# A change to a kernel

A Trainium2 kernel in raw Bass. Each change is traced through the code before it is run; then its result is given, and at the end why.

## The inputs

From the reference program:

~~~python
kernel_name = 'mk_pixart_resid_d1_seqx_r2_c351b1'
~~~

The reference program's inputs, by name, type and shape:

~~~text
x: float32 [8, 512, 512]
ctx_1024: float32 [8, 512, 512]
condB_pt: float32 [8]
_lenS2: int32 [8]
L0_xcond_W_a: float32 [512, 512]
L0_xcond_W_c: float32 [512, 1024]
L0_ffn_slot_init: float32 [64, 512]
L0_ffn_w1: float32 [1024, 256]
L0_ffn_b1: float32 [256]
L0_ffn_w2: float32 [256, 64]
L0_ffn_b2: float32 [64]
L0_ffn_tau: float32 [1]
L0_ffn_Wih: float32 [1536, 512]
L0_ffn_Whh: float32 [1536, 512]
L0_ffn_bih: float32 [1536]
L0_ffn_bhh: float32 [1536]
L0_ffn_wq: float32 [512, 128]
L0_ffn_bq: float32 [128]
L0_ffn_wk: float32 [512, 128]
L0_ffn_bk: float32 [128]
L0_ffn_wv: float32 [512, 512]
L0_ffn_bv: float32 [512]
L0_ffn_ln_g: float32 [512]
L0_ffn_ln_b: float32 [512]
L0_ffn_wvp: float32 [512, 512]
L0_ffn_bvp: float32 [512]
L0_ffn_wo: float32 [512, 512]
L0_ffn_bo: float32 [512]
~~~

## The kernel

This version passes the check below. Parts that the changes do not touch are left out, as marked.

~~~python
from contextlib import ExitStack
import concourse.bass as bass
from concourse import mybir
import numpy as np
F32, F32R, I32 = mybir.dt.float32, mybir.dt.float32r, mybir.dt.int32
ALU, ACT, AX = mybir.AluOpType, mybir.ActivationFunctionType, mybir.AxisListType
P = 128
NB, T, D = 8, 512, 512
KC = D // P
TPB = T // P
NT = NB * TPB
NPAIR = NB // 2
NS, TOPK = 64, 8
DQ, DH = D // 4, D // 2
HC = DH // P
GC = 3 * KC
REACH = 16.0
DEV = 128.0
WIN = 34
UNI, WS = WIN, WIN + 2
WG = 3
NG = -(-NB // WG)
WP = WG * WS
MASKED = 1.0e30
EPS = 1e-5
VECS = (("b1", HC), ("bih", GC), ("bhh", GC), ("bq", 1), ("bk", 1), ("ln_g", KC), ("ln_b", KC), ("bvp", KC), ("b2", 1))
SLOTS = NB * NS
# ... lines 28 to 38 left out
EB = NB - 2
EP, EN, LN = EB // 2, EB * NS, (NB - EB) * NS
def wait(eng, sem, value):
    if value > 0:
        eng.wait_ge(sem, value)
def live(t, lo=0, hi=NT):
    return lo <= t < hi
def program(nc, d):
# ... lines 47 to 49 left out
    cursor = {}
    def region(name, start):
        cursor[name] = start
    def place(name, shape, dt, where):
        size = int(np.prod(shape[1:])) * 4
        at = cursor[where]
        cursor[where] = -(-(at + size) // 32) * 32
        return nc.alloc_sbuf_tensor_at(name, shape, dt, offset=at)
# ... lines 58 to 65 left out
    assert cursor["early_x"] <= cursor["x"]
    region("a1", cursor["x"])
    GW_hi = place("GW_hi", [P, KC, WS + D], F32R, "a1")
    GW_lo = place("GW_lo", [P, KC, WS + D], F32R, "a1")
    EW3 = place("EW3", [WP, NB, D], F32R, "a1")
    G_hi = place("G_hi", [P, KC, NB * WS], F32R, "a1")
    G_lo = place("G_lo", [P, KC, NB * WS], F32R, "a1")
    region("b1", cursor["x"])
    WihT = place("WihT", [P, KC, 3 * D], F32, "b1")
    Wv = place("Wv", [P, KC, D], F32, "b1")
    Wq = place("Wq", [P, KC, DQ], F32, "b1")
# ... lines 77 to 82 stand in the diff
    al_hi = place("al_hi", [P, 2, TPB, P], F32R, "c1")
    al_lo = place("al_lo", [P, 2, TPB, P], F32R, "c1")
    assert cursor["c1"] <= cursor["x"] + KC * 3 * D * 4 + 4096
    a2_start = max(cursor["a1"], cursor["b1"])
    region("a2", a2_start)
    xhT_hi = place("xhT_hi", [P, KC, T], F32R, "a2")
    xhT_lo = place("xhT_lo", [P, KC, T], F32R, "a2")
    SnT = place("SnT", [P, KC, SLOTS], F32, "a2")
    xh = place("xh", [P, D], F32, "a2")
    th = place("th", [P, D], F32, "a2")
    early_end = cursor["a2"]
    h1T = place("h1T", [P, HC, T], F32, "a2")
# ... lines 95 to 116 left out
    V = place("V", [P, NPAIR, D], F32, "b2")
# ... lines 118 to 123 left out
    atT = place("atT", [P, NPAIR, P], F32, "b3")
    yn = place("yn", [P, 2, D], F32, "b3")
    bpb = place("bpb", [P, D], F32, "b3")
    assert cursor["b3"] <= at_of("xT")
    region("b4", at_of("xh"))
    ynT = place("ynT", [P, 2, KC, P], F32, "b4")
    region("b4", at_of("xh"))
    ynT_lo = place("ynT_lo", [P, 2, KC, P], F32R, "b4")
    region("b5", at_of("xT"))
    gr = place("gr", [P, 2, SLOTS], F32, "b5")
    gz = place("gz", [P, 2, SLOTS], F32, "b5")
    gn = place("gn", [P, 2, SLOTS], F32, "b5")
    gd = place("gd", [P, 2, SLOTS], F32, "b5")
    assert cursor["b5"] <= persist_start
    region("c5", at_of("xT"))
    Wp_hi = []
    for c in range(KC):
        region("c5", at_of("xT") + (2 * c + 1) * SLOTS * 4)
        Wp_hi.append(place(f"Wp_hi{c}", [P, D], F32R, "c5"))
    region("c3", at_of("h1T"))
# ... lines 144 to 149 stand in the diff
    siT = place("siT", [P, KC, SLOTS], F32, "keep")
    ghT = place("ghT", [P, GC, NS], F32, "keep")
    region("c6", cursor["keep"])
    Wp_lo = place("Wp_lo", [P, KC, D], F32R, "c6")
    Wp = place("Wp", [P, KC, D], F32, "keep")
    ident = place("ident", [P, P], F32, "keep")
    ones = place("ones", [P, P], F32, "keep")
    bvz = place("bvz", [P, KC, 32], F32, "keep")
    region("cm", cursor["keep"])
    cmean = place("cmean", [P, P], F32, "cm")
    wcs = place("wcs", [P, D], F32, "cm")
    A2_at = cursor["keep"]
    A2 = place("A2", [P, 2, TPB, 2 * NS], F32, "keep")
    slotT = place("slotT", [P, KC, NS], F32, "keep")
    w2s = place("w2s", [P, HC, NS], F32, "keep")
    rows = place("rows", [P, D], F32, "keep")
# ... lines 166 to 185 left out
    hb, slotmean, itau, brz = small("hb", HC), small("slotmean", KC), small("itau", 1), small("brz", GC)
# ... lines 187 to 191 left out
    b1, bih, bhh, bq, bk, lng, lnb, bvp, b2 = (vecs[:, a:a + n] for a, (_, n) in zip(starts, VECS))
# ... lines 193 to 200 left out
    wcl, rowi, gw = early("wcl", NG), early("rowi", NG, I32), early("gw", NG)
    gall = early("gall", TPB * NB)
    winrow = early("winrow", WS + NB)
    jrow, prow = winrow[:, 0:WS], winrow[:, WS:]
    lenf, rast, rend, rsf, anyv = (early(n, NB) for n in ("lenf", "rast", "rend", "rsf", "anyv"))
    leni, rsi, flag = early("leni", NB, I32), early("rsi", NB, I32), early("flag", 1, I32)
    flagf, vlo = early("flagf", 1), early("vlo", NB * WS)
# ... lines 208 to 216 left out
    region("gh", persist_start)
    ghs = place("ghs", [P, GC // 2, P], F32, "gh")
    OST = 8
    region("c2", A2_at)
    ost += [place(f"ost{i}", [P, D], F32, "c2") for i in (2, 3)]
    for i in range(4):
        region("c7", at_of("xT") + 2 * i * SLOTS * 4)
        ost.append(place(f"ost{4 + i}", [P, D], F32, "c7"))
    BANK = 512
    psum = ctx.enter_context(nc.psum_tensor("psum", [P, 8 * BANK], F32))
    banks = [psum[:, i * BANK:(i + 1) * BANK] for i in range(8)]
    H0, H1, trX, SI = banks[4:]
    HB = (H0, H1)
    LGT, LG = H1[:, 0:HT], H1[:, HT:]
    RING, TURN = (banks[2], banks[3], banks[1]), banks[0]
    ROWS31 = banks[1]
# ... lines 233 to 246 stand in the diff
    OA, OB = (banks[0], banks[2]), (banks[1], banks[3])
    OUT = [psum[:, (2 * w + 1) * BANK - HALF:(2 * w + 1) * BANK + HALF] for w in range(2)]
    AT = [OB[w][0:WP, HALF:HALF + P] for w in range(2)]
    def tile_x(t):
# ... lines 251 to 256 left out
    def S(name):
        if name not in sems:
            sems[name] = ctx.enter_context(nc.semaphore("s_" + name))
        return sems[name]
# ... lines 261 to 265 left out
    def mm3(pe, out, w_hi, w_lo, m_hi, m_lo, start, stop):
        pe.matmul(out, w_hi, m_hi, start=start, stop=False)
        pe.matmul(out, w_lo, m_hi, start=False, stop=False)
        return pe.matmul(out, w_hi, m_lo, start=False, stop=stop)
# ... lines 270 to 272 left out
    def chunks(name, lo=0, n=KC):
# ... lines 274 to 276 left out
    def _(sp):
# ... lines 278 to 326 left out
        for bb in range(WG):
            for k, part in enumerate((EW_hi, EW_hi, EW_lo)):
                lo = bb if bb else WG
                n = -(-(NB - lo) // WG)
                sp.dma_start(EW3[k * WS:(k + 1) * WS, lo:lo + WG * (n - 1) + 1:WG, :].bitcast(F32),
                             part[bb * WS:(bb + 1) * WS, lo // WG:lo // WG + n, :].bitcast(F32)).then_inc(S(f"ew3_{bb}"), 16)
        for t in range(6, NT):
            tile_loads(t)
        sp.wait_ge(S("cx"), NT)
# ... lines 336 to 340 left out
        sp.dma_start(Wv[:, :, :], chunks("wv")).then_inc(S("in_v"), 16)
        sp.dma_start(bvr[:, :], d["bv"].broadcast_to([P, D])).then_inc(S("in_v"), 16)
        sp.dma_start(blockmask[:, :], d["blockmask"]).then_inc(S("in_v"), 16)
# ... lines 344 to 346 left out
        for i in range(OST):
            sp.wait_ge(S(f"out{i}"), 16 * (NT // OST))
    @block.gpsimd
    def _(pool):
        done = [0]
        def link(ins):
            done[0] += 1
            ins.then_inc(S("scale"), 1)
            pool.wait_ge(S("scale"), done[0])
# ... lines 356 to 361 left out
        pool.affine_select(out=ident[:, :], in_=ident[:, :], compare_op=ALU.not_equal, fill=1.0, base=0,
                           pattern=[[-1, P]], channel_multiplier=1).then_inc(S("ident"), 1)
        pool.wait_ge(S("rowi"), 1)
        for g in range(NG):
            pool.indirect_dma_start(encw[:, g, :], None, d["enc"],
                                    bass.IndirectOffsetOnAxis(ap=rowi[0:WP, g:g + 1], axis=0)).then_inc(S("encw"), 16)
# ... lines 368 to 371 left out
        def scales1(t, n=2):
            pool.wait_ge(S("ag1"), t + n)
            c = slice(t % 4, t % 4 + n)
            wait(pool, S("sd1"), t // 2)
            link(pool.tensor_scalar(ve1[:, 0:n], mr1[:, c, 1], EPS, None, ALU.add))
            link(pool.tensor_tensor(rr1[:, c], ve1[:, 0:n], neghalf[:, 0:n], ALU.pow))
            pool.tensor_tensor(sd1[:, c], ve1[:, 0:n], rr1[:, c], ALU.mult).then_inc(S("sd1"), 1)
        def low_x(t):
            pool.wait_ge(S("hh"), t + 1)
            pool.tensor_tensor(hT_lo[:, t % 2, :, :], xT[:, t % 4, :, :], hT_hi[:, t % 2, :, :].bitcast(F32),
                               ALU.subtract).then_inc(S("hl"), 1)
        def residual(r):
            pool.wait_ge(S("th"), r + 1)
            pool.tensor_tensor(tile_x(r), tile_x(r), halves(th[:, :]), ALU.add).then_inc(S("x2"), 1)
        def scales2(r):
            pool.wait_ge(S("ag2"), r + 1)
            wait(pool, S("ms2"), r)
# ... lines 389 to 391 left out
            wait(pool, S("xn"), r)
            pool.tensor_scalar(nm2[:, :], mr2[:, 0:1], r2all[:, r:r + 1], -1.0, ALU.mult, ALU.mult).then_inc(S("nm2"), 1)
# ... lines 394 to 413 left out
        pool.tensor_tensor(wcs[:, :], wcs[:, :], Wc2_raw[:, 3, :], ALU.add).then_inc(S("wcs"), 1)
# ... lines 415 to 419 left out
        for s in range(NT):
# ... lines 421 to 424 left out
        for c in range(KC):
            pool.wait_ge(S("gn"), c + 1)
            wait(pool, S("snt"), c - 1)
            pool.tensor_tensor(gd[:, c % 2, 0:EN].rearrange("p (b s) -> p b s", s=NS), bc(slotT[:, c, :], EB, 1),
                               gn[:, c % 2, 0:EN].rearrange("p (b s) -> p b s", s=NS), ALU.subtract).then_inc(S("gd"), 1)
        def scales_y(g):
            pool.wait_ge(S("agb"), g + 1)
            link(pool.tensor_scalar(veb[:, :], mrb[:, 1:2], EPS, None, ALU.add))
# ... lines 433 to 439 stand in the diff
            pool.wait_ge(S("al_hi"), g + 1)
            pool.tensor_tensor(al_lo[:, g % 2, :, :], alT[:, TPB * g:TPB * (g + 1), :], al_hi[:, g % 2, :, :].bitcast(F32),
                               ALU.subtract).then_inc(S("al_lo"), 1)
        def low_slot_values(g):
            pool.wait_ge(S("sv_hi"), g + 1)
            pool.tensor_tensor(SV_lo[:, g, :], SV[:, g % 2, :], SV_hi[:, g, :].bitcast(F32), ALU.subtract).then_inc(S("sv_lo"), 1)
        def out(n):
            t = out_tile(n)
            pool.wait_ge(S("oa"), of_its_kind(n))
            pool.tensor_tensor(halves(ost[n % OST][:, :]), halves(ost[n % OST][:, :]), tile_x(t), ALU.add).then_inc(S("op"), 1)
        for c in range(KC):
            pool.wait_ge(S("wp"), KC + c + 1)
            pool.tensor_tensor(Wp_lo[:, c, :], Wp[:, c, :], Wp_hi[c][:, :].bitcast(F32), ALU.subtract).then_inc(S("wcs"), 1)
# ... lines 453 to 480 stand in the diff
        count = {}
        def link(ins, name):
            count[name] = count.get(name, 0) + 1
            ins.then_inc(S(name), 1)
            v.wait_ge(S(name), count[name])
        def stats1(t):
            v.wait_ge(S(f"x_in{t % 4}"), 16 * (t // 4 + 1))
            wait(v, S("ag1"), t)
            link(v.bn_stats(st1[:, :], tile_x(t)), "stat")
            wait(v, S("sd1"), (t - 4) // 2 + 1)
            v.bn_aggr(mr1[:, t % 4, :], st1[:, :]).then_inc(S("ag1"), 1)
        v.wait_ge(S("in_win"), 16 * 3)
        ast = wast[0:WP, :]
        link(v.tensor_scalar(ast, pw[0:WP, :], REACH, 0.0, ALU.subtract, ALU.max), "win")
        link(v.tensor_scalar(wsi[0:WP, :], ast, float(T - 1), None, ALU.min), "win")
        link(v.tensor_copy(wsf[0:WP, :], wsi[0:WP, :]), "win")
        link(v.tensor_scalar(widx[0:WP, :], wsf[0:WP, :], geo[:, 0:1], None, ALU.add), "win")
        link(v.tensor_scalar(wcl[0:WP, :], widx[0:WP, :], float(T - 1), None, ALU.min), "win")
        v.tensor_tensor(rowi[0:WP, :], wcl[0:WP, :], geo[:, 2:2 + NG], ALU.add).then_inc(S("rowi"), 1)
        link(v.tensor_tensor(wast[0:WP, :], widx[0:WP, :], pw[0:WP, :], ALU.subtract), "win")
        v.tensor_tensor(wcl[0:WP, :], wast[0:WP, :], wast[0:WP, :], ALU.mult).then_inc(S("dist"), 1)
# ... lines 502 to 504 left out
        v.tensor_copy(gall[:, :], gall[:, :]).then_inc(S("dist"), 1)
# ... lines 506 to 517 left out
        link(v.tensor_scalar(madd[:, :], vlo[:, :], 1.0, MASKED, ALU.subtract, ALU.mult), "win")
        link(v.memset(r3(madd[:, :])[:, :, UNI:WS], -MASKED), "win")
        link(v.tensor_scalar(r3(madd[:, :])[:, :, UNI:UNI + 1], bc(anyv[:, :], 1, 2), -MASKED, None, ALU.mult), "win")
        link(v.tensor_reduce(flagf[:, :], anyv[:, :], AX.X, ALU.add), "win")
        v.tensor_scalar(flag[:, :], flagf[:, :], -1.0, float(NB), ALU.mult, ALU.add).then_inc(S("flag"), 1)
        v.wait_ge(S("in_misc"), 16 * 5)
        link(v.scalar_tensor_tensor(itau[:, :], itau[:, :], -1.0, itau[:, :], ALU.mult, ALU.max), "rt")
        link(v.tensor_scalar(itau[:, :], itau[:, :], 0.1, None, ALU.add), "rt")
        link(v.reciprocal(itau[:, :], itau[:, :]), "rt")
        link(v.tensor_scalar(w2s[:, :, :], w2_raw[:, :, :], itau[:, :], None, ALU.mult), "rt")
        link(v.tensor_scalar(b2s[:, :], b2, itau[:, :], None, ALU.mult), "rt")
        link(v.tensor_reduce(slotmean[:, :], slotT[:, :, :], AX.X, ALU.add), "rt")
        v.tensor_scalar(slotmean[:, :], slotmean[:, :], 1.0 / NS, None, ALU.mult).then_inc(S("slotmean"), 1)
        v.wait_ge(S("flag"), 1)
        f = v.value_load(flag[0:1, 0:1], min_val=0, max_val=NB)
        for c in range(KC):
# ... lines 534 to 540 stand in the diff
                v.wait_ge(S("u_mm"), i + 1)
# ... lines 542 to 551 stand in the diff
            v.wait_ge(S("pre"), G_DONE + c + 1)
            src = banks[4 + c][:, 0:NB * WS]
            link(v.tensor_copy(G_hi[:, c, :], src), "g")
            v.tensor_tensor(G_lo[:, c, :], src, G_hi[:, c, :].bitcast(F32), ALU.subtract).then_inc(S("g_lo"), 1)
        stats1(1)
        v.wait_ge(S("pre"), WM_DONE)
        link(v.tensor_tensor(Wc2_raw[:, :, :], Wc2_raw[:, :, :], bc(banks[0], KC, 1), ALU.add), "split")
# ... lines 559 to 565 stand in the diff
            link(v.tensor_scalar(EW_hi[:, g, :], banks[4 + g][0:WP, :], gw[0:WP, g:g + 1], None, ALU.mult), "ew")
            link(v.scalar_tensor_tensor(EW_lo[:, g, :], banks[4 + g][0:WP, :], gw[0:WP, g:g + 1],
                                        EW_hi[:, g, :].bitcast(F32), ALU.mult, ALU.subtract), "ew")
        g3 = lambda a: a.rearrange("p (j s) -> p j s", s=NS)
        b3 = lambda a: a.rearrange("p (b s) -> p b s", s=NS)
        def gate_in(c, gate):
            dst, name = ((gr, "gr_in"), (gz, "gz_in"))[gate]
            wait(v, S("snt"), c - 1)
            v.wait_ge(S("gi"), 3 * c + gate + 1)
            v.tensor_tensor(b3(dst[:, c % 2, 0:EN]), b3(RING[gate][:, 0:EN]),
                            bc(ghT[:, gate * KC + c, :], EB, 1), ALU.add).then_inc(S(name), 1)
        def candidate_in(c):
            w = c % 2
            v.wait_ge(S("gr"), c + 1)
            link(v.scalar_tensor_tensor(b3(gn[:, w, 0:EN]), b3(gr[:, w, 0:EN]), 1.0, bc(ghT[:, 2 * KC + c, :], EB, 1),
                                        ALU.add, ALU.mult), "zl")
            v.wait_ge(S("gi"), 3 * c + 3)
            v.tensor_tensor(gn[:, w, 0:EN], RING[2][:, 0:EN], gn[:, w, 0:EN], ALU.add).then_inc(S("gn_in"), 1)
        def new_slots(c):
# ... lines 585 to 588 left out
            v.scalar_tensor_tensor(SnT[:, c, 0:EN], gz[:, w, 0:EN], 0.5, gn[:, w, 0:EN], ALU.mult, ALU.add).then_inc(S("snt"), 1)
        def extras(s):
# ... lines 591 to 594 left out
            if s == BIAS_STEP + 1:
                v.wait_ge(S("own"), OWN_ROW)
                v.tensor_tensor(rows[:, :], H0, rows[:, :], ALU.add).then_inc(S("bp"), 1)
            if s == GATES_STEP + 2:
# ... lines 599 to 601 left out
                v.tensor_copy(ghs[:, 0:KC, :], SI.rearrange("p (c n) -> p c n", c=KC)).then_inc(S("ghs"), 1)
            if s == GATES_STEP + 3:
                v.wait_ge(S("own"), OWN_N)
                v.tensor_copy(ghs[:, KC:, :], H1[:, 0:HALF].rearrange("p (c n) -> p c n", n=P)).then_inc(S("ghs"), 1)
            if s == GATES_STEP + 4:
                v.wait_ge(S("own"), OWN_RZ_TURNED)
                v.tensor_tensor(ghT[:, 0:2 * KC, :].rearrange("p (g c) s -> p g c s", g=2),
                                SI.rearrange("p (c g s) -> p g c s", c=KC, g=2),
                                bc(brz[:, 0:2 * KC].rearrange("p (g c) -> p g c", g=2), NS, 3), ALU.add).then_inc(S("gh"), 1)
            if s == GATES_STEP + 6:
# ... lines 612 to 615 left out
                v.tensor_scalar(ghT[:, 2 * KC:, :], ghT[:, 2 * KC:, :], 0.5, None, ALU.mult).then_inc(S("gh"), 1)
        def low_xh(r):
# ... lines 618 to 620 left out
            v.tensor_tensor(xhT_lo[:, :, dst], bank.rearrange("p (c n) -> p c n", c=KC),
                            xhT_hi[:, :, dst].bitcast(F32), ALU.subtract).then_inc(S("xl"), 1)
        def scores_max(s):
# ... lines 624 to 628 left out
            v.tensor_scalar(nmr[:, :], negmax[:, :], rr1[:, s % 4:s % 4 + 1], None, ALU.mult).then_inc(S("nmr"), 1)
        def stats2(r):
            v.wait_ge(S("x2"), r + 1)
            link(v.bn_stats(st2[:, :], tile_x(r)), "stat")
            wait(v, S("ms2"), r)
            v.bn_aggr(mr2[:, :], st2[:, :]).then_inc(S("ag2"), 1)
        def weights_of(s):
# ... lines 636 to 638 left out
            wait(v, S("at"), s)
            st = stack[:, :].rearrange("p (a n) -> p a n", a=3)
            link(v.tensor_scalar(st[:, 0:3:2, :].bitcast(F32R), bc(e[:, :], 2, 1), ev[:, :], None, ALU.mult), "soft")
            v.scalar_tensor_tensor(st[:, 1, :], e[:, :], ev[:, :], st[:, 0, :], ALU.mult, ALU.subtract).then_inc(S("al"), 1)
# ... lines 643 to 646 left out
        def topk(b, part):
# ... lines 648 to 651 left out
            if part == 1:
                v.wait_ge(S("m8"), TPB * (b + 1))
                v.tensor_tensor(lsub[:, :, :], lgs[:, :, :], bc(m8[:, :, 0], NS, 2), ALU.subtract).then_inc(S("ls"), 1)
                for q in range(TPB):
                    v.match_replace(kept[:, q, :], m8[:, q, :], lgs[:, q, :], -3.0e38).then_inc(S("mr"), 1)
            if part == 2:
# ... lines 658 to 665 left out
                wait(v, S("si"), TPB * (b - 2))
                if b // 2 >= 2:
                    v.wait_ge(S("tt"), b // 2 - 1)
                v.tensor_tensor(A2[:, b // 2 % 2, :, par * NS:(par + 1) * NS], kept[:, :, :], bc(kr[:, :], NS, 2),
                                ALU.mult).then_inc(S("a2"), 1)
        def slot_inputs(b):
# ... lines 672 to 674 left out
            wait(v, S("st"), b)
            v.tensor_scalar(sin[:, :], SI[:, 0:HALF], SI[:, HALF:HALF + 1], rden[:, :],
                            ALU.subtract, ALU.mult).then_inc(S("sin"), 1)
# ... lines 678 to 700 left out
        v.wait_ge(S("ag2"), NT - 1)
# ... lines 702 to 730 left out
        def late_gate_in(gate):
            dst, name = ((gr, "gr_in"), (gz, "gz_in"))[gate]
            v.wait_ge(S("gi_late"), gate + 1)
            v.wait_ge(S("snt"), KC)
            for b in range(NB - EB):
                v.tensor_tensor(late(dst)[:, :, b, :], l4(LATE[gate])[:, :, b, :], ghT[:, gate * KC:(gate + 1) * KC, :],
                                ALU.add).then_inc(S(name), 1)
# ... lines 738 to 742 left out
        def late_candidate_in():
            v.wait_ge(S("gi_late"), 3)
            v.tensor_tensor(gn[:, 0, :], LATE[2], gn[:, 0, :], ALU.add).then_inc(S("gn_in"), 1)
        def late_new_slots():
# ... lines 747 to 749 left out
            v.scalar_tensor_tensor(SnT[:, :, EN:], gz[:, 0, :].rearrange("p (c n) -> p c n", c=KC), 0.5,
                                   gn[:, 0, :].rearrange("p (c n) -> p c n", c=KC), ALU.mult, ALU.add).then_inc(S("snt"), 1)
        def scores(lo, hi, n):
# ... lines 753 to 755 left out
            v.tensor_reduce(nmax4[:, lo:hi], sc[:, lo:hi, :], AX.X, ALU.max, negate=True).then_inc(S("smx"), 1)
        def weights(lo, hi):
            v.wait_ge(S("sex"), hi)
            link(v.reciprocal(arec4[:, lo:hi], asum4[:, lo:hi]), "soft")
            v.tensor_tensor(at[:, lo:hi, :], at[:, lo:hi, :], bc(arec4[:, lo:hi], P, 2), ALU.mult).then_inc(S("satt"), 1)
        def weights_turned(lo, hi, n):
            v.wait_ge(S("satT"), n)
            v.tensor_copy(atT[:, lo:hi, :], s3(ATB)[:, lo:hi, :]).then_inc(S("atT"), 1)
        def values(g):
            v.wait_ge(S("v"), g + 1)
            v.tensor_tensor(V[:, g, :], VB[g], bvr[:, :], ALU.add).then_inc(S("vs"), 1)
        def stats_y(g):
            v.wait_ge(S("y"), g + 1)
            link(v.bn_stats(stb[:, :], YB[g]), "stat")
            v.bn_aggr(mrb[:, :], stb[:, :]).then_inc(S("agb"), 1)
        def norm_y(g):
            v.wait_ge(S("rsb"), g + 1)
# ... lines 773 to 782 stand in the diff
            wait(v, S("sv_lo"), g - 1)
            v.tensor_tensor(SV[:, g % 2, :], VB[g], bpb[:, :], ALU.add).then_inc(S("sv"), 1)
        def outs(m):
            v.wait_ge(S("oc"), 2 * m + 2)
            for par in range(2):
                n = 2 * m + par
                if by_pool(n):
                    continue
                t = out_tile(n)
                wait(v, S(f"out{n % OST}"), 16 * (n // OST))
                v.scalar_tensor_tensor(halves(ost[n % OST][:, :]), halves(out_banks(m)[par]), dev_of(t), tile_x(t),
                                       ALU.mult, ALU.add).then_inc(S("o"), 1)
        late_gate_in(0)
        late_gate_in(1)
# ... lines 797 to 803 stand in the diff
        values(1)
        weights_turned(0, EP, 1)
        values(2)
        scores(EP, NPAIR, 2)
        stats_y(0)
        norm_y(0)
        weights(EP, NPAIR)
# ... lines 811 to 832 stand in the diff
        done = [0]
        def link(ins):
            done[0] += 1
            ins.then_inc(S("act_prep"), 1)
            act.wait_ge(S("act_prep"), done[0])
        for k in range(KC):
            act.dma_start(Wo[:, k, :], d["wo"][k * P:(k + 1) * P, :]).then_inc(S(f"in_wo{k}"), 16)
        act.wait_ge(S("const"), 1)
        for dst, src in ((slotT[:, :, :], chunks("slotT")), (w2_raw[:, :, :], chunks("w2", 0, HC)),
                         (vecs[:, :], d["vecs"]), (itau[:, :], d["tau"].broadcast_to([P, 1])),
# ... lines 843 to 851 stand in the diff
        link(act.mul(wneg[:, :], wsum[:, :], -1.0 / D))
        for c in range(KC):
            act.activation(WaT[:, c, :], WaT[:, c, :], ACT.Identity, bias=wneg[:, c:c + 1]).then_inc(S("wa"), 1)
        for c in range(KC):
            act.wait_ge(S("wp_mm"), c + 1)
            act.copy(Wp[:, c, :], banks[4 + c]).then_inc(S("wp"), 1)
        def high_x(t):
            act.wait_ge(S(f"xT_in{t % 4}"), 16 * (t // 4 + 1))
            wait(act, S("gwd"), t - 1)
            act.copy(hT_hi[:, t % 2, :, :], xT[:, t % 4, :, :]).then_inc(S("hh"), 1)
        def gate(c, n):
            buf, name = ((gr, "gr"), (gz, "gz"))[n]
            act.wait_ge(S(name + "_in"), c + 1)
            act.activation(buf[:, c % 2, 0:EN], buf[:, c % 2, 0:EN], ACT.Tanh, scale=0.5).then_inc(S(name), 1)
# ... lines 866 to 869 left out
        def high_xh(r):
# ... lines 871 to 874 left out
            wait(act, S("w1"), 4 * (b - 1) + 2 * h + 2 if b else 0)
            dst = slice(r % TPB * P, r % TPB * P + P)
            bank = ROWS31 if r == NT - 1 else trX
            act.copy(xhT_hi[:, :, dst], bank.rearrange("p (c n) -> p c n", c=KC)).then_inc(S("xhh"), 1)
        def exp_of(s):
            act.wait_ge(S("nmr"), s + 1)
            wait(act, S("al"), s)
            act.activation(e[:, :], scm[:, :], ACT.Exp, bias=nmr[:, :], scale=rr1[:, s % 4:s % 4 + 1],
                           accum_out=esum[:, :]).then_inc(S("ex"), 1)
        def turned_weights(s):
            act.wait_ge(S("at"), s + 1)
            wait(act, S("cx"), s)
            act.copy(aTs[0:WP, :], AT[s % 2]).then_inc(S("as"), 1)
        def norm2(r):
            act.wait_ge(S("nm2"), r + 1)
            if r == NT - 1:
                act.wait_ge(S("x2"), NT)
            else:
                wait(act, S("t2"), r)
            act.activation(halves((th if r == NT - 1 else xh)[:, :]), tile_x(r), ACT.Identity, bias=nm2[:, :], scale=r2all[:, r:r + 1]).then_inc(S("xn"), 1)
        def tanh_of(s):
            act.wait_ge(S("cx"), s + 1)
            wait(act, S("x2"), s)
            act.activation(th[:, :], OUT[s % 2], ACT.Tanh, scale=rr1[:, s % 4:s % 4 + 1]).then_inc(S("th"), 1)
        def gelu(b, h):
            act.wait_ge(S("w1"), 4 * b + 2 * h + 2)
            wait(act, S("lg"), 2 * b - 1)
            for o in range(HC):
                act.activation(h1T[:, o, h * HT:(h + 1) * HT], HB[h][:, o * HT:(o + 1) * HT], ACT.Gelu,
                               bias=hb[:, o:o + 1]).then_inc(S("ge"), 1)
# ... lines 905 to 911 left out
        def turned_alpha(b, bank):
            act.wait_ge(S("tt"), b // 2 + 1)
            act.copy(alT[:, b // 2 * TPB:(b // 2 + 1) * TPB, :], bank.rearrange("p (q n) -> p q n", q=TPB)).then_inc(S("te"), 1)
        def exp_top(b):
            act.wait_ge(S("ls"), b + 1)
            act.activation(lsub[:, :, :], lsub[:, :, :], ACT.Exp).then_inc(S("ek"), 1)
# ... lines 918 to 979 left out
        def late_gate(n):
            buf, name = ((gr, "gr"), (gz, "gz"))[n]
            act.wait_ge(S(name + "_in"), KC + NB - EB)
            act.activation(buf[:, 0, :], buf[:, 0, :], ACT.Tanh, scale=0.5).then_inc(S(name), 1)
        def high_Wp(c):
            act.wait_ge(S("snt"), KC)
            act.copy(Wp_hi[c][:, :], Wp[:, c, :]).then_inc(S("wp"), 1)
        def query_key(lo, hi, n):
            for i, (dst, bias) in enumerate(((qT, bq), (kT, bk))):
                act.wait_ge(S("qk"), n + i + 1)
                act.activation(dst[:, lo:hi], banks[i][:, lo:hi], ACT.Identity, bias=bias[:, :]).then_inc(S("qkT"), 1)
        def exps(lo, hi, n):
            act.wait_ge(S("smx"), n)
            for g in range(lo, hi):
                act.activation(at[:, g, :], sc[:, g, :], ACT.Exp, bias=nmax4[:, g:g + 1],
                               accum_out=asum4[:, g:g + 1]).then_inc(S("sex"), 1)
# ... lines 996 to 1002 stand in the diff
            act.copy(ynT_hi[:, g % 2, :, :], ynT[:, g % 2, :, :]).then_inc(S("yhi"), 1)
        def high_slot_values(g):
# ... lines 1005 to 1014 stand in the diff
            act.activation(ost[n % OST][:, :], out_banks(n // 2)[n % 2], ACT.Identity, scale=dev_of(out_tile(n))).then_inc(S("oa"), 1)
        act.wait_ge(S("bp_all"), 1)
        act.copy(bpb[:, :], VB[1]).then_inc(S("bpb"), 1)
        high_Wp(0)
        high_Wp(1)
        late_gate(0)
# ... lines 1021 to 1053 stand in the diff
        for k in range(KC):
            pe.wait_ge(S(f"in_wo{k}"), 32)
            for c in range(KC):
                last = pe.matmul(banks[4 + c], WvpT[:, k, c * P:(c + 1) * P], Wo[:, k, :], start=k == 0, stop=k == KC - 1)
                if k == KC - 1:
                    last.then_inc(S("wp_mm"), 1)
        pe.wait_ge(S("ident"), 1)
        pe.wait_ge(S("const"), 4)
        pe.wait_ge(S("encw"), 16 * NG)
        for c in range(KC):
            for g in range(NG):
                last = pe.transpose(banks[c][:, g * WP:(g + 1) * WP], encw[:, g, c * P:(c + 1) * P], ident[0:WP, 0:WP])
            last.then_inc(S("encT"), 1)
        pe.wait_ge(S("encWT"), 1)
        pe.wait_ge(S("in_w1b"), 16)
        pe.wait_ge(S("slotmean"), 1)
        for o in range(HC):
            for k in range(KC):
# ... lines 1072 to 1078 stand in the diff
            pe.wait_ge(S("encWT"), KC)
            pe.sem_inc(S("u_read"), 1)
            with pe.Fori(0, NB * KC) as i:
                pe.wait_ge(S("u_in"), 16 * i + 16)
                pe.wait_ge(S("u_out"), i + 1)
                for l in range(TPB):
                    last = pe.matmul(banks[1][:, 0:1], encf[:, l, :], gall[:, bass.ds(l * NB + i // KC, 1)],
                                     start=l == 0, stop=l == TPB - 1)
# ... lines 1087 to 1093 stand in the diff
            pe.wait_ge(S("wp"), c + 1)
            for k in range(KC):
                last = pe.matmul(banks[4 + c][:, 0:NB * WS], WaT[:, k, c * P:(c + 1) * P], encWT[:, k, 0:NB * WS],
# ... lines 1097 to 1103 stand in the diff
            pe.wait_ge(S("g_lo"), g + 1)
            for k in range(KC):
                last = pe.matmul(banks[4 + g][0:WP, :], encWT[:, k, g * WP:(g + 1) * WP], Wc1T[:, k, :],
                                 start=k == 0, stop=k == KC - 1)
            last.then_inc(S("pre"), 1)
        def extras(s):
            if s == BIAS_STEP:
                pe.wait_ge(S("wcs"), 1)
                for k in range(KC):
                    last = pe.matmul(H0[32 * k:32 * (k + 1), :], bvz[:, k, :], Wo[:, k, :], start=True, stop=True)
                last.then_inc(S("own"), 1)
            if s == GATES_STEP:
                pe.wait_ge(S("in_whh"), 16)
                for k in range(KC):
                    for h in range(2):
                        last = pe.matmul(SI[h * NS:(h + 1) * NS, :], slotT[:, k, :], WhhT[:, k, h * D:(h + 1) * D],
# ... lines 1120 to 1138 left out
        def early_gate(c, gate):
            i = 3 * c + gate
            pe.wait_ge(S(f"in_wih{c}"), 16)
            if i == 0:
                pe.wait_ge(S("siv"), EB)
                pe.wait_ge(S("th"), NT)
            if i == 2:
                pe.wait_ge(S("xl"), NT)
# ... lines 1147 to 1152 left out
        def first_layer(s, part):
            for b in range(NB):
                if s in W1_STEP[b]:
                    n = W1_STEP[b].index(s)
                    h, o = n // HC, n % HC
                    if not part:
# ... lines 1159 to 1162 left out
                        wait(pe, S("ge"), 4 * (b - 1) + 2 * h + 2 if b else 0)
                        if h:
                            wait(pe, S("lgs"), b)
# ... lines 1166 to 1171 left out
        def logits(b):
            pe.wait_ge(S("ge"), 4 * (b + 1))
            wait(pe, S("lgs"), b)
# ... lines 1175 to 1184 left out
        def slot_sums(b, q):
            if q == 0:
                pe.wait_ge(S("a2"), b + 1)
                pe.wait_ge(S("gh"), 2)
                wait(pe, S("sin"), b)
# ... lines 1190 to 1194 left out
        def turn_alpha(b, bank, slots):
            wait(pe, S("siv"), slots)
# ... lines 1197 to 1199 left out
        def turn_slots(b, bank):
            pe.wait_ge(S("sin"), b + 1)
            wait(pe, S("siv"), b)
            wait(pe, S("te"), b // 2)
# ... lines 1204 to 1206 left out
        def turn_rows(r, slots, pairs):
            pe.wait_ge(S("xn"), r + 1)
            if r == NT - 1:
                pe.wait_ge(S("th"), NT - 1)
            else:
                wait(pe, S("xl"), r)
                wait(pe, S("siv"), slots)
                wait(pe, S("te"), pairs)
# ... lines 1215 to 1218 left out
        def score(s):
            hi, lo = hT_hi[:, s % 2, :, :], hT_lo[:, s % 2, :, :]
            pe.wait_ge(S("hl"), s + 1)
            wait(pe, S("th"), s - 1)
# ... lines 1223 to 1228 left out
        def right_half(s):
            hi, lo = hT_hi[:, s % 2, :, :], hT_lo[:, s % 2, :, :]
# ... lines 1231 to 1234 left out
        def turn_weights(s):
            pe.wait_ge(S("al"), s + 1)
            pe.matmul(AT[s % 2], stack[:, :], ident[:, :], start=False, stop=True, is_transpose=True,
                      skip_group_check=True).then_inc(S("at"), 1)
# ... lines 1239 to 1248 left out
        def step(s):
# ... lines 1250 to 1264 left out
            if turns:
                wait(pe, S("xl"), min(s - 2, NT))
# ... lines 1267 to 1286 left out
        pe.wait_ge(S("th"), NT - 1)
# ... lines 1288 to 1321 left out
        def query_key(lo, hi):
            for n, W in enumerate((Wq, Wk)):
                for k in range(KC):
                    last = pe.matmul(banks[n][:, lo:hi], W[:, k, :], SnT[:, k, lo:hi], start=k == 0, stop=k == KC - 1)
                last.then_inc(S("qk"), 1)
        def scores(lo, hi):
            for g in range(lo, hi):
                at_g = slice(g * P, (g + 1) * P)
                last = pe.matmul(SB[:, at_g], qT[:, at_g], kT[:, at_g], start=True, stop=True)
            last.then_inc(S("ss"), 1)
# ... lines 1332 to 1339 stand in the diff
            for g in range(lo, hi):
# ... lines 1341 to 1356 stand in the diff
                pe.wait_ge(S("ynT"), KC * (1 if g == 2 else 3))
            for c in range(KC):
                last = pe.transpose(YT[g][:, c * P:(c + 1) * P], yn[:, g % 2, c * P:(c + 1) * P], ident[:, :])
            last.then_inc(S("ytr"), 1)
        def values_of(g):
            pe.wait_ge(S("wcs"), 2 + KC)
            pe.wait_ge(S("ylo"), g + 1)
            if g > 1:
                pe.wait_ge(S("sv"), g - 1)
            for c in range(KC):
                last = mm3(pe, VB[g], ynT_hi[:, g % 2, c, :], ynT_lo[:, g % 2, c, :], Wp_hi[c][:, :], Wp_lo[:, c, :],
                           c == 0, c == KC - 1)
            last.then_inc(S("sv_mm"), 1)
        def late_gate(gate):
            for c in range(KC):
                for k in range(KC):
                    last = pe.matmul(LATE[gate][:, c * LN:(c + 1) * LN], WihT[:, k, (3 * c + gate) * P:(3 * c + gate + 1) * P],
                                     siT[:, k, EN:], start=k == 0, stop=k == KC - 1)
            last.then_inc(S("gi_late"), 1)
        def outs(m):
            g, q = m // TPB, m % TPB
# ... lines 1378 to 1385 stand in the diff
                for par in range(2):
                    at_b = slice(par * NS, (par + 1) * NS)
                    last = pe.matmul(out_banks(m)[par], w[at_b, :], mv[at_b, g, :], start=n == 0, stop=n == 2)
                    if n == 2:
                        last.then_inc(S("oc"), 1)
        pe.wait_ge(S("te"), NPAIR)
        pe.wait_ge(S("bp"), 1)
        pe.wait_ge(S("siv"), NB)
        pe.matmul(VB[1], ones[:, :], rows[:, :], start=True, stop=True).then_inc(S("bp_all"), 1)
        for gate in range(3):
            late_gate(gate)
        pe.wait_ge(S("snt"), KC)
        pe.wait_ge(S("in_qk"), 32)
        query_key(0, EN)
        pe.wait_ge(S("in_v"), 48)
        values(0)
        pe.wait_ge(S("qkT"), 2)
        scores(0, EP)
        pe.wait_ge(S("bpb"), 1)
        for g in range(1, EP):
            values(g)
        weights_turned(0, EP, 1)
        pe.wait_ge(S("snt"), KC + 1)
        query_key(EN, SLOTS)
        y_of(0)
        pe.wait_ge(S("qkT"), 4)
        scores(EP, NPAIR)
        y_of(1)
        values(3)
        y_turned(0)
        y_of(2)
        weights_turned(EP, NPAIR, 2)
        y_turned(1)
        pe.wait_ge(S("vs"), NPAIR)
# ... lines 1420 to 1436 stand in the diff
           L0_ffn_w2, L0_ffn_b2, L0_ffn_tau, L0_ffn_Wih, L0_ffn_Whh, L0_ffn_bih, L0_ffn_bhh, L0_ffn_wq, L0_ffn_bq,
           L0_ffn_wk, L0_ffn_bk, L0_ffn_wv, L0_ffn_bv, L0_ffn_ln_g, L0_ffn_ln_b, L0_ffn_wvp, L0_ffn_bvp,
           L0_ffn_wo, L0_ffn_bo):
# ... lines 1440 to 1443 left out
    def columns(a):
        return _np.asarray(a).reshape(-1, P).T
    def row(a):
        return _np.asarray(a).reshape(1, -1)
    def turned(a):
        return _np.asarray(a).T
# ... lines 1450 to 1479 left out
~~~

## The check

Each version is built for the chip and then run in the instruction-level simulator with its race detector on. The run must end, and the outputs must be finite and agree with the reference within bounds. A version can fail by a data race, a semaphore race, a deadlock, NaN or inf, wrong values, a read of memory that it has not written, or a refusal by the build. The simulator fills memory that was never written with NaN and refuses most reads of bytes that still belong to an earlier tile. The race detector takes semaphore waits and drains, with what follows from them, as order. Queue order serves between TensorE's matmuls and transposes, except in the row-tile case below; on another engine it does not order a compute instruction's write after an earlier compute instruction's read, whatever the distance. It also counts as data races, when nothing orders them, two engines on one PSUM bank and 32-partition quadrant, reads included; two matmuls from different row tiles of one tiling mode into one bank and quadrant; and two Pool instructions in which different Q7 cores both read or both write the same 16 partitions, the cores being counted from each operand's start partition. A wait on an engine's compute instruction covers its earlier compute instructions. Most reads of SBUF or PSUM bytes last written under another tensor's name are refused, padding included.

## Change 1, to the kernel above

~~~diff
--- before.py
+++ after.py
@@ -77,6 +77,11 @@
     Wk = place("Wk", [P, KC, DQ], F32, "b1")
     bvr = place("bvr", [P, D], F32, "b1")
     blockmask = place("blockmask", [P, P], F32, "b1")
+    V1, VN = P, SLOTS - P
+    region("v1", cursor["x"])
+    Wv_hi = place("Wv_hi", [P, KC, D], F32R, "v1")
+    Wv_lo = place("Wv_lo", [P, KC, D], F32R, "v1")
+    SnT_hi = place("SnT_hi", [P, KC, VN], F32R, "v1")
     region("c1", cursor["x"])
     SV_hi = place("SV_hi", [P, NPAIR, D], F32R, "c1")
     SV_lo = place("SV_lo", [P, NPAIR, D], F32R, "c1")
@@ -144,6 +149,8 @@
     ynT_hi = place("ynT_hi", [P, 2, KC, P], F32R, "c3")
     region("keep", persist_start)
     alT = place("alT", [P, NPAIR * TPB, P], F32, "keep")
+    region("v2", cursor["keep"])
+    SnT_lo = place("SnT_lo", [P, KC, VN], F32R, "v2")
     region("c4", cursor["keep"])
     SV = place("SV", [P, 2, D], F32, "c4")
     ost = [place(f"ost{i}", [P, D], F32, "c4") for i in range(2)]
@@ -233,14 +240,14 @@
     LATE = (H0, H1, SI)
     SB, ATB, VB, YB = banks[2], H0, (banks[3], banks[6], banks[3], banks[6]), (H1, SI, H1, SI)
     YT = (banks[0], banks[1], banks[0], banks[0])
-    OB2 = ((banks[2], H0), (banks[1], H1))
+    OB2 = ((banks[2], H0), (banks[1], H1), (banks[0], SI))
     def out_banks(m):
-        return OB2[m % 2]
+        return OB2[m % 2] if m < 6 else OB2[(2, 0, 1)[m % 3]]
     def out_tile(n):
         g, q, par = n // (2 * TPB), n // 2 % TPB, n % 2
         return 2 * TPB * g + TPB * par + q
     def by_pool(n):
-        return n % 3 == 2
+        return n > 4 and n % 3 == 2
     def of_its_kind(n):
         return len([i for i in range(n + 1) if by_pool(i) == by_pool(n)])
     SC = BANK - HALF - WS
@@ -433,7 +440,6 @@
             pool.tensor_tensor(mrb[:, 1:2], veb[:, :], neghalf[:, 0:1], ALU.pow).then_inc(S("rsb"), 1)
         def low_y(g):
             pool.wait_ge(S("yhi"), g + 1)
-            pool.wait_ge(S("ylo"), g)
             pool.tensor_tensor(ynT_lo[:, g % 2, :, :], ynT[:, g % 2, :, :], ynT_hi[:, g % 2, :, :].bitcast(F32),
                                ALU.subtract).then_inc(S("ylo"), 1)
         def low_alpha(g):
@@ -453,28 +459,26 @@
         pool.wait_ge(S("gn"), 2 * KC)
         for b in range(NB - EB):
             pool.tensor_tensor(late(gd)[:, :, b, :], slotT[:, :, :], late(gn)[:, :, b, :], ALU.subtract).then_inc(S("gd"), 1)
-        pool.wait_ge(S("snt"), KC + 1)
-        low_alpha(0)
-        low_alpha(1)
         scales_y(0)
         scales_y(1)
+        low_y(0)
         scales_y(2)
+        low_alpha(0)
+        low_y(1)
         low_slot_values(0)
         scales_y(3)
         low_y(2)
+        low_alpha(1)
         low_slot_values(1)
-        out(2)
+        out(5)
         low_y(3)
-        out(5)
         low_alpha(2)
+        low_slot_values(2)
         out(8)
         out(11)
-        low_slot_values(2)
-        out(14)
+        low_slot_values(3)
         low_alpha(3)
-        out(17)
-        low_slot_values(3)
-        for n in range(20, NT, 3):
+        for n in range(14, NT, 3):
             out(n)
     @block.vector
     def _(v):
@@ -534,7 +538,7 @@
             v.wait_ge(S("encT"), c + 1)
             v.tensor_copy(encWT[:, c, :], banks[c][:, 0:NG * WP]).then_inc(S("encWT"), 1)
         v.wait_ge(S("encWT"), KC)
-        v.wait_ge(S("gall"), 1)
+        v.wait_ge(S("gauss"), 2)
         with v.If(f > 0):
             v.sem_inc(S("u_out"), 1)
             with v.Fori(0, NB * KC) as i:
@@ -542,10 +546,10 @@
                 v.tensor_copy(encWT[:, bass.ds(i % KC, 1), bass.ds((i // KC) * WS + UNI, 1)],
                               bc(banks[1][:, 0:1], 1, 1)).then_inc(S("u_out"), 1)
                 v.wait_ge(S("u_out"), i + 2)
-        v.tensor_copy(flagf[:, :], anyv[:, 0:1]).then_inc(S("u_done"), 1)
+        v.tensor_copy(flagf[:, :], anyv[:, 0:1]).then_inc(S("first_row"), 1)
         stats1(0)
         v.wait_ge(S("pre"), HB_DONE)
-        v.tensor_tensor(hb[:, :], banks[0][:, 0:HC], b1, ALU.add).then_inc(S("hb"), 1)
+        v.tensor_tensor(hb[:, :], banks[0][:, 0:HC], b1, ALU.add).then_inc(S("first_row"), 1)
         link(v.tensor_tensor(brz[:, 0:2 * KC], bih[:, 0:2 * KC], bhh[:, 0:2 * KC], ALU.add), "rt")
         link(v.tensor_copy(brz[:, 2 * KC:], bhh[:, 2 * KC:]), "rt")
         for c in range(KC):
@@ -559,7 +563,7 @@
         link(v.tensor_copy(GW_hi[:, :, WS:], Wc2_raw[:, :, :]), "split")
         link(v.tensor_tensor(GW_lo[:, :, WS:], Wc2_raw[:, :, :], GW_hi[:, :, WS:].bitcast(F32), ALU.subtract), "split")
         stats1(2)
-        v.wait_ge(S("gw"), 1)
+        v.wait_ge(S("gauss"), 1)
         link(v.tensor_scalar(gw[0:WP, :], gw[0:WP, :], geo[:, 1:2], None, ALU.max), "rt")
         for g in range(NG):
             v.wait_ge(S("pre"), EW_DONE + g + 1)
@@ -773,10 +777,21 @@
             wait(v, S("ytr"), g - 1)
             v.tensor_scalar(yn[:, g % 2, :], YB[g], mrb[:, 0:1], mrb[:, 1:2], ALU.subtract, ALU.mult).then_inc(S("yn"), 1)
             v.wait_ge(S("yn"), g + 1)
-        def low_y(g):
-            v.wait_ge(S("yhi"), g + 1)
-            v.tensor_tensor(ynT_lo[:, g % 2, :, :], ynT[:, g % 2, :, :], ynT_hi[:, g % 2, :, :].bitcast(F32),
-                            ALU.subtract).then_inc(S("ylo"), 1)
+        def turned_y(g):
+            v.wait_ge(S("ytr"), g + 1)
+            wait(v, S("sv_mm"), g - 1)
+            wait(v, S("ynT"), KC * g)
+            for c in range(KC // 2, KC):
+                v.tensor_scalar(ynT[:, g % 2, c, :], YT[g][:, c * P:(c + 1) * P], lng[:, c:c + 1], lnb[:, c:c + 1],
+                                ALU.mult, ALU.add).then_inc(S("ynT"), 1)
+        def low_values_weight():
+            v.wait_ge(S("vhi"), 1)
+            v.tensor_tensor(Wv_lo[:, :, :], Wv[:, :, :], Wv_hi[:, :, :].bitcast(F32), ALU.subtract).then_inc(S("vlo"), 1)
+        def low_slots(lo, hi, n):
+            v.wait_ge(S("vhi"), n)
+            at_s = slice(lo - V1, hi - V1)
+            v.tensor_tensor(SnT_lo[:, :, at_s], SnT[:, :, lo:hi], SnT_hi[:, :, at_s].bitcast(F32),
+                            ALU.subtract).then_inc(S("vlo"), 1)
         def slot_values(g):
             v.wait_ge(S("sv_mm"), g + 1)
             v.wait_ge(S("bpb"), 1)
@@ -797,7 +812,10 @@
         late_candidate_own()
         late_candidate_in()
         v.wait_ge(S("in_v"), 48)
+        low_values_weight()
         late_new_slots()
+        low_slots(V1, EN, 2)
+        low_slots(EN, SLOTS, 3)
         scores(0, EP, 1)
         values(0)
         weights(0, EP)
@@ -811,22 +829,26 @@
         stats_y(1)
         norm_y(1)
         values(3)
+        turned_y(0)
+        stats_y(2)
         weights_turned(EP, NPAIR, 2)
-        low_y(0)
-        stats_y(2)
+        turned_y(1)
         norm_y(2)
-        low_y(1)
         slot_values(0)
         stats_y(3)
+        turned_y(2)
+        outs(0)
         norm_y(3)
+        outs(1)
         slot_values(1)
-        for m in range(6):
-            outs(m)
+        outs(2)
+        outs(3)
+        turned_y(3)
+        outs(4)
         slot_values(2)
-        for m in (6, 7):
-            outs(m)
+        outs(5)
         slot_values(3)
-        for m in range(8, NT // 2):
+        for m in range(6, NT // 2):
             outs(m)
     @block.scalar
     def _(act):
@@ -843,9 +865,9 @@
                          (bpr, d["bo"])):
             act.dma_start(dst, src).then_inc(S("in_misc"), 16)
         act.wait_ge(S("dist"), 2)
-        act.activation(gw[0:WP, :], wcl[0:WP, :], ACT.Exp, scale=-1.0 / DEV).then_inc(S("gw"), 1)
+        act.activation(gw[0:WP, :], wcl[0:WP, :], ACT.Exp, scale=-1.0 / DEV).then_inc(S("gauss"), 1)
         link(act.activation(gall[:, :], gall[:, :], ACT.Exp, scale=-1.0 / DEV))
-        act.mul(gall[:, :], gall[:, :], 1.0 / T).then_inc(S("gall"), 1)
+        act.mul(gall[:, :], gall[:, :], 1.0 / T).then_inc(S("gauss"), 1)
         act.wait_ge(S("in_wa"), 16)
         for c in range(KC):
             link(act.activation(junk[:, :], WaT[:, c, :], ACT.Identity, accum_out=wsum[:, c:c + 1]))
@@ -996,7 +1018,7 @@
         def turned_y(g):
             act.wait_ge(S("ytr"), g + 1)
             wait(act, S("sv_mm"), g - 1)
-            for c in range(KC):
+            for c in range(KC // 2):
                 act.activation(ynT[:, g % 2, c, :], YT[g][:, c * P:(c + 1) * P], ACT.Identity,
                                bias=lnb[:, c:c + 1], scale=lng[:, c:c + 1]).then_inc(S("ynT"), 1)
             act.wait_ge(S("ynT"), KC * (g + 1))
@@ -1005,10 +1027,16 @@
             act.wait_ge(S("sv"), g + 1)
             act.copy(SV_hi[:, g, :], SV[:, g % 2, :]).then_inc(S("sv_hi"), 1)
         def high_alpha(g):
-            act.wait_ge(S("gi_late"), 3)
+            act.wait_ge(S("v"), NPAIR)
             act.wait_ge(S("te"), g + 1)
             wait(act, S("oc"), 2 * TPB * (g - 1))
             act.copy(al_hi[:, g % 2, :, :], alT[:, TPB * g:TPB * (g + 1), :]).then_inc(S("al_hi"), 1)
+        def high_values_weight():
+            act.wait_ge(S("in_v"), 48)
+            act.wait_ge(S("gi_late"), 3)
+            act.copy(Wv_hi[:, :, :], Wv[:, :, :]).then_inc(S("vhi"), 1)
+        def high_slots(lo, hi):
+            act.copy(SnT_hi[:, :, lo - V1:hi - V1], SnT[:, :, lo:hi]).then_inc(S("vhi"), 1)
         def scaled_out(n):
             act.wait_ge(S("oc"), 2 * (n // 2) + 2)
             wait(act, S(f"out{n % OST}"), 16 * (n // OST))
@@ -1021,33 +1049,34 @@
         high_Wp(2)
         high_Wp(3)
         late_gate(1)
+        high_values_weight()
         act.wait_ge(S("gn_in"), KC + 1)
         for c in range(KC):
             act.activation(gn[:, 0, c * LN:(c + 1) * LN], gn[:, 0, c * LN:(c + 1) * LN], ACT.Tanh,
                            bias=bih[:, 2 * KC + c:2 * KC + c + 1]).then_inc(S("gn"), 1)
+        high_slots(V1, EN)
         query_key(0, EN, 0)
+        act.wait_ge(S("snt"), KC + 1)
+        high_slots(EN, SLOTS)
         exps(0, EP, 1)
-        high_alpha(0)
-        high_alpha(1)
         query_key(EN, SLOTS, 2)
         exps(EP, NPAIR, 2)
+        high_alpha(0)
         turned_y(0)
         turned_y(1)
+        high_alpha(1)
         high_slot_values(0)
         turned_y(2)
         high_slot_values(1)
-        scaled_out(2)
+        scaled_out(5)
         turned_y(3)
-        scaled_out(5)
         high_alpha(2)
+        high_slot_values(2)
         scaled_out(8)
         scaled_out(11)
-        high_slot_values(2)
-        scaled_out(14)
+        high_slot_values(3)
         high_alpha(3)
-        scaled_out(17)
-        high_slot_values(3)
-        for n in range(20, NT, 3):
+        for n in range(14, NT, 3):
             scaled_out(n)
     @block.tensor
     def _(pe):
@@ -1072,7 +1101,7 @@
                 last = pe.matmul(banks[0][:, o:o + 1], w1b[:, k, o * P:(o + 1) * P], slotmean[:, k:k + 1],
                                  start=k == 0, stop=k == KC - 1)
         last.then_inc(S("pre"), 1)
-        pe.wait_ge(S("gall"), 1)
+        pe.wait_ge(S("gauss"), 2)
         pe.wait_ge(S("flag"), 1)
         f = pe.value_load(flag[0:1, 0:1], min_val=0, max_val=NB)
         with pe.If(f > 0):
@@ -1087,7 +1116,7 @@
                 last.then_inc(S("u_mm"), 1)
                 pe.wait_ge(S("u_mm"), i + 1)
                 pe.sem_inc(S("u_read"), 1)
-        pe.wait_ge(S("u_done"), 1)
+        pe.wait_ge(S("first_row"), 1)
         pe.wait_ge(S("encWT"), KC)
         pe.wait_ge(S("wa"), KC)
         for c in range(KC):
@@ -1097,7 +1126,7 @@
                                  start=k == 0, stop=k == KC - 1)
             last.then_inc(S("pre"), 1)
         pe.wait_ge(S("wcs"), 2)
-        pe.wait_ge(S("hb"), 1)
+        pe.wait_ge(S("first_row"), 2)
         pe.matmul(banks[0], cmean[:, :], wcs[:, :], start=True, stop=True).then_inc(S("pre"), 1)
         pe.wait_ge(S("in_wc1"), 16)
         for g in range(NG):
@@ -1332,8 +1361,15 @@
         def values(g):
             if g > 1:
                 pe.wait_ge(S("vs"), g - 1)
+            if g:
+                pe.wait_ge(S("vlo"), 2 if g < EP else 3)
             for k in range(KC):
-                last = pe.matmul(VB[g], SnT[:, k, g * P:(g + 1) * P], Wv[:, k, :], start=k == 0, stop=k == KC - 1)
+                if g == 0:
+                    last = pe.matmul(VB[g], SnT[:, k, 0:P], Wv[:, k, :], start=k == 0, stop=k == KC - 1)
+                else:
+                    at_g = slice(g * P - V1, (g + 1) * P - V1)
+                    last = mm3(pe, VB[g], SnT_hi[:, k, at_g], SnT_lo[:, k, at_g], Wv_hi[:, k, :], Wv_lo[:, k, :],
+                               k == 0, k == KC - 1)
             last.then_inc(S("v"), 1)
         def weights_turned(lo, hi, n):
             pe.wait_ge(S("satt"), n)
@@ -1341,16 +1377,14 @@
                 last = pe.transpose(ATB[:, g * P:(g + 1) * P], at[:, g, :], ident[:, :])
             last.then_inc(S("satT"), 1)
         def y_of(g):
-            pe.wait_ge(S("atT"), 1 + g // EP)
-            pe.wait_ge(S("vs"), g + 1)
             if g > 1:
                 pe.wait_ge(S("yn"), g - 1)
             yb = YB[g]
-            pe.matmul(yb, atT[:, g, :], V[:, g, :], start=True, stop=True)
             for c in range(KC):
-                last = pe.matmul(yb[:, c * P:(c + 1) * P], SnT[:, c, g * P:(g + 1) * P], ident[:, :],
-                                 start=False, stop=c == KC - 1, skip_group_check=True)
-            last.then_inc(S("y"), 1)
+                pe.transpose(yb[:, c * P:(c + 1) * P], SnT[:, c, g * P:(g + 1) * P], ident[:, :])
+            pe.wait_ge(S("atT"), 1 + g // EP)
+            pe.wait_ge(S("vs"), g + 1)
+            pe.matmul(yb, atT[:, g, :], V[:, g, :], start=False, stop=True, skip_group_check=True).then_inc(S("y"), 1)
         def y_turned(g):
             pe.wait_ge(S("yn"), g + 1)
             if g > 1:
@@ -1378,8 +1412,15 @@
             if q == 0:
                 pe.wait_ge(S("al_lo"), g + 1)
                 pe.wait_ge(S("sv_lo"), g + 1)
-            if m > 1:
-                for n in (2 * m - 4, 2 * m - 3):
+            if m == 1:
+                pe.wait_ge(S("ylo"), 2)
+                pe.wait_ge(S("yn"), 3)
+            if m == 6:
+                pe.wait_ge(S("ylo"), NPAIR)
+                pe.wait_ge(S("yn"), NPAIR)
+            if m > 1 and m != 6:
+                used = m - 2 if m < 6 else m - 3
+                for n in (2 * used, 2 * used + 1):
                     pe.wait_ge(S("oa" if by_pool(n) else "o"), of_its_kind(n))
             w_hi, w_lo = al_hi[:, g % 2, q, :], al_lo[:, g % 2, q, :]
             for n, (w, mv) in enumerate(((w_hi, SV_hi), (w_lo, SV_hi), (w_hi, SV_lo))):
@@ -1420,17 +1461,17 @@
         values_of(0)
         y_of(3)
         y_turned(2)
-        values_of(1)
         outs(0)
         outs(1)
+        values_of(1)
+        outs(2)
+        outs(3)
         y_turned(3)
-        for m in (2, 3, 4, 5):
-            outs(m)
         values_of(2)
-        outs(6)
-        outs(7)
+        outs(4)
+        outs(5)
         values_of(3)
-        for m in range(8, NT // 2):
+        for m in range(6, NT // 2):
             outs(m)
     ctx.close()
 def kernel(x, ctx_1024, condB_pt, _lenS2, L0_xcond_W_a, L0_xcond_W_c, L0_ffn_slot_init, L0_ffn_w1, L0_ffn_b1,
~~~

### Trace

1. The hunks, in order.
 - Layout: `Wv_hi`, `Wv_lo` and `SnT_hi` at `cursor["x"]`; `SnT_lo` after `alT`.
 - Output banks: third pair `(banks[0], SI)`; `by_pool` starts at n=5.
 - Pool: `low_y` drops its `ylo` wait and takes all four g; new order.
 - Vector: `gall`/`gw` become `gauss`; `u_done`/`hb` become `first_row`.
 - Vector: `low_y` becomes `turned_y` (chunks 2, 3 of `YT[g]`), plus `low_values_weight` and `low_slots`; new order.
 - ScalarE: `gauss`; `turned_y` shrinks to chunks 0, 1; `high_alpha` waits `v`; `high_values_weight` and `high_slots` are added; new order.
 - TensorE: renamed waits; `values(g>0)` uses `mm3`; `y_of` transposes first and accumulates after; `outs` gets new bank waits and order.

2. Layout. `Wv_hi` takes 4*512*4 = 8192 B and `Wv_lo` the same. `SnT_hi` takes 4*384*4 = 6144 B. The total of 22528 B lies inside `WihT` (24576 B), so `Wv` itself is not touched. Is `WihT` still in use? `high_values_weight` has `act.wait_ge(S("gi_late"), 3)`, after the last late gate. `SnT_lo` (6144 B) lies over `siT` (8192 B), whose last printed reader is also `late_gate`. `low_slots` waits `vhi` 2, which follows the same wait. Closed.

3. The later tenants of those bytes. `al_hi` starts at 16384, over `SnT_hi`. `high_alpha` waits `v` >= 4, so every `values` matmul is done, and `values(3)` needed `vlo` 3. `SV_hi` and `SV_lo` come after `sv`, which follows `sv_mm` and so follows `values(3)` in TensorE order. `SV` and `ost0` over `SnT_lo` are written after `sv_mm` and `oc`. Closed.

4. New value splits. ScalarE raises `vhi` to 1 (Wv), 2 (slots 128..383) and 3 (384..511). Vector waits 1, 2, 3 and raises `vlo` in the same way. `values(1)` waits 2, `values(2)` and `values(3)` wait 3. The slots past EN are read after `act.wait_ge(S("snt"), KC + 1)`. `late_new_slots` precedes `low_slots` on Vector, and its `snt` does not need `vhi` 2. There is no cycle. Slices for g=1..3 are 0:128, 128:256, 256:384, all inside VN=384.

5. Renamed semaphores. `gauss` is raised twice by ScalarE, with a `link` wait between. Value 1 means `gw` and value 2 means `gall`. `first_row` is raised twice by Vector, and the second follows a `pre` wait. Could one wait be met by different increments? Both semaphores have a single raising engine in fixed order, so no. Waits on the old names in omitted lines cannot be judged.

6. Count on `ynT`, now raised by two engines. ScalarE adds 2 for g=0 and Vector adds 2. ScalarE then waits 4 before its next round, and Vector has `wait(v, S("ynT"), KC * g)`, so 4 before g=1. The value 4 can only come from all four g=0 increments. TensorE's waits of 4 and 12 for `y_turned(2)` and `y_turned(3)` are met the same way. Counts close, and so does SBUF: the two engines write disjoint chunks of `ynT`.

7. PSUM access in those same functions. ScalarE:
 `act.wait_ge(S("ytr"), g + 1)` ... `act.activation(ynT[:, g % 2, c, :], YT[g][:, c * P:(c + 1) * P], ...)` for c=0,1.
 Vector:
 `v.wait_ge(S("ytr"), g + 1)` ... `v.tensor_scalar(ynT[:, g % 2, c, :], YT[g][:, c * P:(c + 1) * P], ...)` for c=2,3.
 For g=0 `YT[0]` is `banks[0]`. ScalarE reads columns 0..255 and Vector 256..511 of one 2 KiB bank, both on all 128 partitions. Is there an order? Vector's `wait(v, S("sv_mm"), -1)` and `wait(v, S("ynT"), 0)` emit nothing. ScalarE's `ynT` wait to 4 comes after its own reads. The shared `ytr` wait orders both after TensorE but not with each other.

8. Could the surrounding program order them for g=0? Before its reads ScalarE finished `exps(EP, NPAIR, 2)` and `high_alpha(0)`. Before its own reads Vector ran `values(3)`, which waits `v` 4. Neither waits for an increment that the other posts after its bank reads. For g=1 (`banks[1]`), Vector's wait of 4 covers g=0's increments only, and ScalarE's is the same. For g=2 and g=3 (`banks[0]`) the pattern repeats. The Trainium skill's PSUM page states that ScalarE-read with VectorE-read on one bank and quadrant collides even at disjoint columns, and the check counts reads. This is a conflict of two unordered accesses.

9. `y_of`. Four `pe.transpose(yb[:, c * P:(c + 1) * P], ...)` fill the bank, then `pe.matmul(yb, atT..., start=False, ...)` adds over 512 columns. The PSUM page says that a matmul with `first_mm` clears written-bits over the whole bank. If `pe.transpose` carries that flag by default, the bits of columns 0..383 are clear after the fourth one, and the matmul overwrites there and loses the residual SnT. The default of `start` is not printed; `turn_weights` spells out `start=False, is_transpose=True` through `matmul`, which hints that the helper starts a group. This is a likely second fault, of wrong values.

10. Output bank rotation. m=0: (2, H0). m=1: (1, H1), after `ylo` 2 (`YT[1]` read) and `yn` 3 (`YB[2]` read). m=2..5 alternate with used = m-2. m=6 takes (0, SI) after `ylo` 4 and `yn` 4. m=7 gives index 7%3=1, so `OB2[0]`, last used by m=4, and used = 4. m=8 gives `OB2[1]`, used = 5. m=9 gives `OB2[2]`, used = 6. Closed.

11. Liveness. TensorE runs outs(0), outs(1), values_of(1), outs(2), outs(3), y_turned(3). Vector runs turned_y(2), outs(0), norm_y(3), outs(1), slot_values(1), outs(2), outs(3), turned_y(3). ScalarE's `scaled_out(5)` waits `oc` 6, which is given by outs(2) ahead of `y_turned(3)`. Pool has low_alpha(0) and low_slot_values(0) before outs(0) needs them. No cycle is found.

12. Weighing. The ScalarE and Vector reads of `banks[0]` in `turned_y(0)` are unordered on every schedule and are reported while the kernel runs. The `y_of` written-bit loss would show only when outputs are compared and depends on an unprinted default. The forecast is a data race on a PSUM bank.

Verdict before the run: it fails with a data race (chance of passing: 4 in 100).

### Result

The version failed with a data race.

~~~text
PsumBankConflict: PSUM bank conflict (core 0): DVE READ(psum) and the earlier Activation READ(psum) both use PSUM bank 0, partitions 0-31, and nothing orders them: the earlier instruction is Activation instruction #314 and engine DVE is only synchronized with Activation instructions through #311.
Prior Instruction I-3608 : ACT Activation out=[dt.float32@ynT_99_set+128:[[1024, 128], [1, 128]]] in=[dt.float32@psum_set+128:[[4096, 128], [1, 128]], dt.float32@vecs_173_set+33:[[41, 128], [1, 1]], dt.float32@vecs_173_set+29:[[41, 128], [1, 1]], 0] func=ActivationFunctionType.Identity  update:S[s_ynT]++1
Current Instruction I-2712 : DVE TensorScalarPtr wait:S[s_ytr]>=1 out=[dt.float32@ynT_99_set+256:[[1024, 128], [1, 128]]] in=[dt.float32@psum_set+256:[[4096, 128], [1, 128]], dt.float32@vecs_173_set+30:[[41, 128], [1, 1]], dt.float32@vecs_173_set+34:[[41, 128], [1, 1]]] op0=AluOpType.mult reverse0=False op1=AluOpType.add reverse1=False apply_transpose=False is_tensor_scalar_addr=False is_scalar_tensor_tensor=False is_tensor_tensor_scan=False negate_second_output=False  update:S[s_ynT]++1
~~~

## Trying a fix

Steps 7 and 8 found this fault: ScalarE's and Vector's halves of `turned_y` both read PSUM bank 0, and Activation #314 lies beyond the #311 known to DVE. Waiting for ScalarE's half inside Vector's `turned_y` orders all four rounds. Step 9's likely loss in `y_of` is mended too.

~~~diff
--- before.py
+++ after.py
@@ -781,5 +781,5 @@
             v.wait_ge(S("ytr"), g + 1)
             wait(v, S("sv_mm"), g - 1)
-            wait(v, S("ynT"), KC * g)
+            v.wait_ge(S("ynT"), KC * g + KC // 2)
             for c in range(KC // 2, KC):
                 v.tensor_scalar(ynT[:, g % 2, c, :], YT[g][:, c * P:(c + 1) * P], lng[:, c:c + 1], lnb[:, c:c + 1],
@@ -1382,5 +1382,6 @@
             yb = YB[g]
             for c in range(KC):
-                pe.transpose(yb[:, c * P:(c + 1) * P], SnT[:, c, g * P:(g + 1) * P], ident[:, :])
+                pe.matmul(yb[:, c * P:(c + 1) * P], SnT[:, c, g * P:(g + 1) * P], ident[:, :],
+                          start=c == 0, stop=False, skip_group_check=True)
             pe.wait_ge(S("atT"), 1 + g // EP)
             pe.wait_ge(S("vs"), g + 1)
~~~

Vector adds nothing to `ynT` in a round before its wait, so `KC * g + 2` can come only from ScalarE's two reads of that round. ScalarE's half never needs Vector's half of the same round, so no cycle appears. In `y_of` only the first identity matmul clears written-bits; the next three overwrite their clear columns and the last adds to all four. The remaining risk is a hidden fault in the new order or left-out lines. Chance of passing: 80 in 100.

The patched version passed the check.

The run confirms that nothing reported remains under the check; the patched version was not run on a chip. Ordering the bank reads cures the fault and gives up the overlap of the two halves within a round. The plain identity matmuls in `y_of` also give up the change's transposes. No run tested that hunk alone, so it is not proven that it was needed.

## Why change 1 failed

The deciding rule is that two engines on one PSUM bank and quadrant need an order, reads included. It stands in the check and in the Trainium skill's PSUM page. Before the change ScalarE alone read all four chunks of each `YT[g]`, so the rule, which is between two engines, did not apply between those reads. The same page measured ScalarE-read against VectorE-read, at disjoint columns too, as a collision with mostly wrong data.

The trace in hindsight. The forecast was right, and step 7 decided it. Step 8's search for a surrounding order holds at g=0, the pair that was reported; the collisions that it expects for g=1, 2 and 3 were not run.

Step 4 has a false detail: it says that `values(2)` waits `vlo` 3, but `EP` is 3, so `2 if g < EP else 3` makes `values(2)` wait 2. Its conclusion stands, since `vlo` 2 covers slots 256..383.

Step 9 rested on an unprinted default of `pe.transpose`. The patched version does not depend on it: it writes `start=c == 0` in plain identity matmuls, so only the first of the four clears the bank's bits.

Step 5 left waits in omitted lines unjudged, and step 2 relied on the last printed reader of `siT`. The passing run reported no fault at either.

To carry over. When a change lets two engines access one PSUM bank and quadrant, as by splitting the evacuation of a tile between ScalarE and VectorE, check that waits, direct or through another engine, order the accesses, even if both only read and the columns are disjoint. A shared wait on the TensorE producer orders neither reader against the other.
